# A change to a kernel

A Trainium2 kernel in raw Bass for eight cores. Each change is traced through the code before it is run; then its result is given, and at the end why.

## The inputs

From the reference program:

~~~python
kernel_name = 'mk_sandwich_d1_jaxref_2048_504ff4'
def setup_inputs(seed: int = 0):
    np.random.seed(seed)
    _w = jnp.asarray
    def _L0_attn_setup():
        import jax, jax.numpy as jnp
        import numpy as np
        NUM_HEADS = 16
        def _l2_normalize_complex(z):
            n = jnp.sqrt(jnp.sum(jnp.abs(z) ** 2, axis=-1, keepdims=True))
            return z / n
        key = jax.random.key(seed)
        k1, k2, k3, k4 = jax.random.split(key, 4)
        B, S, D = (4, 4096, 2048)
        scale = 1.0 / np.sqrt(D)
        return {'x': jax.random.normal(k1, (B, S, D), dtype=jnp.float32), 'W_q': jax.random.normal(k2, (D, D), dtype=jnp.float32) * scale, 'W_kv': jax.random.normal(k3, (D, D), dtype=jnp.float32) * scale, 'W_o': jax.random.normal(k4, (D, D), dtype=jnp.float32) * scale}
    _L0_attn_in = _L0_attn_setup()
    def _L0_ffn_setup():
        import jax, jax.numpy as jnp
        import numpy as np
        K = 2
        SCALING = 16.0 / 16.0
        key = jax.random.key(seed)
        ks = jax.random.split(key, 7)
        B, T, D, O, E, R = (2, 4096, 2048, 2048, 8, 16)
        return {'x': jax.random.normal(ks[0], (B, T, D), dtype=jnp.float32), 'W': jax.random.normal(ks[1], (O, D), dtype=jnp.float32) * (1.0 / np.sqrt(D)), 'b': jax.random.normal(ks[2], (O,), dtype=jnp.float32) * 0.02, 'lora_A': jax.random.normal(ks[3], (E, R, D), dtype=jnp.float32) * (1.0 / np.sqrt(D)), 'lora_B': jax.random.normal(ks[4], (E, O, R), dtype=jnp.float32) * 0.02, 'gate_w': jax.random.normal(ks[5], (E, D), dtype=jnp.float32) * 0.02, 'gate_b': jax.random.normal(ks[6], (E,), dtype=jnp.float32) * 0.02}
    _L0_ffn_in = _L0_ffn_setup()
    _d = {
        "L0_attn_x": _L0_attn_in["x"],
        "L0_attn_W_q": _L0_attn_in["W_q"],
        "L0_attn_W_kv": _L0_attn_in["W_kv"],
        "L0_attn_W_o": _L0_attn_in["W_o"],
        "L0_ffn_W": _L0_ffn_in["W"],
        "L0_ffn_b": _L0_ffn_in["b"],
        "L0_ffn_lora_A": _L0_ffn_in["lora_A"],
        "L0_ffn_lora_B": _L0_ffn_in["lora_B"],
        "L0_ffn_gate_w": _L0_ffn_in["gate_w"],
        "L0_ffn_gate_b": _L0_ffn_in["gate_b"],
    }
    _x0 = _d["L0_attn_x"]
    _d["L0_attn_x"] = jax.random.normal(jax.random.fold_in(jax.random.key(seed), 1), (8, 2048, 2048), dtype=_x0.dtype)
    del _x0
    return _d
~~~

## The kernel

This version passes the check below.

~~~python
import numpy as np
import ml_dtypes
import concourse.bass as bass
import concourse.mybir as mybir
from concourse.bass_utils import run_bass_kernel_spmd
F32 = mybir.dt.float32
BF16 = mybir.dt.bfloat16
AF = mybir.ActivationFunctionType
ALU = mybir.AluOpType
D = 2048
S = 2048
NT = 16
HD = 128
NCH = 16
NSET = 16
EPS = 1e-5
NCORES = 8
BF = ml_dtypes.bfloat16
def _host_consts():
    j = np.arange(HD)
    f = np.arange(64)
    ang = 2.0 * np.pi * (np.outer(f, j) % HD) / HD
    alt = np.where(j % 2 == 0, 1.0, -1.0)
    fwd = np.zeros((HD, HD))
    fwd[:64] = np.cos(ang) / 8.0
    fwd[64:] = -np.sin(ang) / 8.0
    fwd[0] = (1.0 + alt) / 16.0
    fwd[64] = (1.0 - alt) / 16.0
    inv = np.zeros((HD, HD))
    inv[:, :64] = np.cos(ang).T / 128.0
    inv[:, 64:] = -np.sin(ang).T / 128.0
    inv[:, 0] = (1.0 + alt) / 256.0
    inv[:, 64] = (1.0 - alt) / 256.0
    bones = np.zeros((HD, HD))
    bones[:64, :64] = 1.0
    bones[64:, 64:] = 1.0
    sgn = -np.ones((HD, 1), dtype=np.float32)
    sgn[0] = 1.0
    sgn[64] = 1.0
    return dict(phit=np.ascontiguousarray(fwd.T).astype(BF), psi=inv.astype(BF),
                bones=bones.astype(BF), ident=np.eye(HD).astype(BF), sgn=sgn)
def slot_of(s, b):
    return 2 * b + s if s < 2 else 8 + 4 * (s - 2) + b
SLOTS = [(i % 2, i // 2) for i in range(8)] + [(s, b) for s in range(2, NSET) for b in range(4)]
LAST = len(SLOTS) - 1
NPART = [8, 8, 8, 4]
def fold_w_at(s, a):
    if s < 3:
        return 8 * s + 4 * a
    if s < 11:
        return 24 + 16 * (s - 3) + 4 * a
    return 152 + 8 * (s - 11) + 4 * a
def fold_o_at(h):
    return 24 + 16 * (h // 2) + 8 + 4 * (h % 2)
FIRST_FOLDS = [4, 5, 6, 7, 0, 1, 2, 3, 4, 5, 6, 7, 4, 5, 6, 7]
NFOLD = 192
def fold_bank(n):
    return FIRST_FOLDS[n] if n < 16 else 4 + n % 3
def fold_before(n):
    for m in range(n - 1, -1, -1):
        if fold_bank(m) == fold_bank(n):
            return m
    return None
def by_dve(n):
    return n < 24 and n % 2 == 1
def copied_act(n):
    return n // 2 + 1 if n < 24 else n - 11
def copied_dve(n):
    return (n + 1) // 2
def raw_slot_w(s, a):
    return 2 * s + a if s < 2 else a
def raw_count_w(s):
    return 1 if s < 2 else s
def quarters(t):
    return [1, 0, 2, 3] if t == 15 else [0, 1, 2, 3]
def ybank(t, nn):
    return 2 * ((2 * t + nn // 2) % 4) + nn % 2
def fbank(t, nn):
    return 2 * ((2 * t + nn // 2) % 3) + nn % 2
def build_nc():
    nc = bass.Bass("TRN2", target_bir_lowering=False,
                   dynamic_dma_scratch_size=16384)
    xt_d = nc.dram_tensor("xt", [4, 128, 8192], F32, kind="ExternalInput")
    x_d = nc.dram_tensor("x", [S, D], F32, kind="ExternalInput")
    wq_d = nc.dram_tensor("wq", [D, D], F32, kind="ExternalInput")
    wkv_d = nc.dram_tensor("wkv", [D, D], F32, kind="ExternalInput")
    wot_d = nc.dram_tensor("wot", [D, D], F32, kind="ExternalInput")
    wt_d = nc.dram_tensor("wt", [D, D], F32, kind="ExternalInput")
    agw_d = nc.dram_tensor("agw", [128, NCH * 136], F32, kind="ExternalInput")
    bbt_d = nc.dram_tensor("bbt", [128, D], F32, kind="ExternalInput")
    bias_d = nc.dram_tensor("bias", [128, D], F32, kind="ExternalInput")
    gb_d = nc.dram_tensor("gb", [128, 8], F32, kind="ExternalInput")
    phit_d = nc.dram_tensor("phit", [HD, HD], BF16, kind="ExternalInput")
    psi_d = nc.dram_tensor("psi", [HD, HD], BF16, kind="ExternalInput")
    bones_d = nc.dram_tensor("bones", [HD, HD], BF16, kind="ExternalInput")
    ident_d = nc.dram_tensor("ident", [HD, HD], BF16, kind="ExternalInput")
    sgn_d = nc.dram_tensor("sgn", [HD, 1], F32, kind="ExternalInput")
    x1s_d = nc.dram_tensor("x1s", [S, D], BF16, kind="Internal")
    xns_d = nc.dram_tensor("xns", [NT, 128, D], BF16, kind="Internal")
    wos_d = nc.dram_tensor("wos", [128, 4 * 8192], BF16, kind="Internal")
    out_d = nc.dram_tensor("out", [S, D], F32, kind="ExternalOutput")
    XT = nc.alloc_sbuf_tensor("XT", [128, 32768], BF16)
    VH = nc.alloc_sbuf_tensor("VH", [128, 32768], BF16)
    WK = nc.alloc_sbuf_tensor("WK", [128, 39936], BF16)
    XTF = XT.bitcast(F32)
    WKF = WK.bitcast(F32)
    PHIT = nc.alloc_sbuf_tensor("PHIT", [HD, HD], BF16)
    PSI = nc.alloc_sbuf_tensor("PSI", [HD, HD], BF16)
    BONES = nc.alloc_sbuf_tensor("BONES", [HD, HD], BF16)
    IDENT = nc.alloc_sbuf_tensor("IDENT", [HD, HD], BF16)
    SM = nc.alloc_sbuf_tensor("SM", [128, 144], F32)
    RAW = [WK[:, i * 2048:(i + 1) * 2048] for i in range(4)]
    WF = [WK[:, 8192 + i * 4096:8192 + (i + 1) * 4096] for i in range(3)]
    KT = WK[:, 20480:24576]
    QT = WK[:, 24576:28672]
    KT2 = VH[:, 10 * 2048:12 * 2048]
    KC = WK[:, 28672:32768]
    SQ2 = [WK[:, 32768 + i * 1536:32768 + i * 1536 + 1024] for i in range(2)]
    SQS = [WK[:, 33792 + i * 1536:33792 + i * 1536 + 512] for i in range(2)]
    LNT = [WKF[:, 17920 + i * 512:17920 + (i + 1) * 512] for i in range(2)]
    INV = [WK[:, 37888 + i * 512:37888 + (i + 1) * 512] for i in range(2)]
    T1A = VH[:, 14 * 2048:16 * 2048]
    T1B = WK[:, 0:4096]
    STG = [VH[:, 12 * 2048:13 * 2048], VH[:, 13 * 2048:14 * 2048]]
    AGW = WK[:, 28672:30848]
    BBT = WK[:, 32896:34944]
    X = [WK[:, 32896:34944], WK[:, 34944:36992]]
    XN = WK[:, 36992:39040]
    XNF = WKF[:, 18496:19520]
    XB = [WK[:, 28672:30720], WK[:, 30848:32896]]
    XAS = [WK[:, 39040 + i * 128:39040 + (i + 1) * 128] for i in range(2)]
    XAST = [WK[:, 39296 + i * 128:39296 + (i + 1) * 128] for i in range(2)]
    BIAS = XTF[:, 2048:4096]
    X1R = [XT[:, 8192 + i * 2048:8192 + (i + 1) * 2048] for i in range(3)]
    Y = [XTF[:, 7168 + i * 2048:7168 + (i + 1) * 2048] for i in range(3)]
    def xb_index(t):
        return t - 13 if t >= 14 else t % 2
    def xb_uses(t):
        return 0 if t == 15 else 7 if t == 14 else t // 2
    def xpairs(t):
        n = [14336, 15424][t % 2]
        return WKF[:, n:n + 1024]
    def xb_index(t):
        return t % 2
    def xb_uses(t):
        return t // 2
    def xblocks(t):
        return XB[t % 2]
    def xn_rows(t):
        return X1R[2] if t == 0 else VH[:, t * 2048:(t + 1) * 2048]
    def xn(t, c):
        return xn_rows(t).rearrange("p (b n v) -> p b v n", b=8, v=2)[:, c // 2, c % 2, :]
    def wchunk(c, lo, hi):
        base = WK if c < 14 else XT
        off = c * 2048 if c < 14 else (c - 14) * 2048
        return base[:, off + lo:off + hi]
    SGN = SM[:, 0:1]
    EPSC = SM[:, 1:2]
    ZERO = SM[:, 2:3]
    SUM = [SM[:, 3 + i:4 + i] for i in range(2)]
    NMEAN = [SM[:, 5 + i:6 + i] for i in range(2)]
    ST = SM[:, 8:32]
    MV = SM[:, 32:34]
    LV = SM[:, 34:35]
    RS = SM[:, 35:36]
    NMR = SM[:, 36:37]
    ST3 = SM[:, 40:64]
    MV3 = SM[:, 64:66]
    LV3 = SM[:, 66:67]
    RS3 = SM[:, 67:68]
    GBB = SM[:, 72:80]
    LG = SM[:, 80:88]
    M8 = SM[:, 88:96]
    EX = SM[:, 96:104]
    W8 = SM[:, 104:112]
    NM1 = SM[:, 112:113]
    GS = SM[:, 113:114]
    GR = SM[:, 114:115]
    PS = nc.alloc_psum_tensor("PS", [128, 4096], F32)
    PSB = PS.bitcast(BF16)
    def bank(b, lo=0, hi=512):
        return PS[:, b * 512 + lo:b * 512 + hi]
    def spec(s):
        if s == 2:
            return KT2
        return KT if s % 2 == 0 else QT
    def spec_block(s, b):
        return spec(s).rearrange("p (r t) -> p r t", r=2)[:, :, b * 512:(b + 1) * 512]
    def sem(name):
        return nc.alloc_semaphore(name)
    d_phit, d_bones, d_sgn = sem("d_phit"), sem("d_bones"), sem("d_sgn")
    d_psi, d_ident, d_gb = sem("d_psi"), sem("d_ident"), sem("d_gb")
    d_raw = [sem("d_raw%d" % i) for i in range(4)]
    d_xt = [[sem("d_xt%d_%d" % (b, k)) for k in range(NPART[b])] for b in range(4)]
    d_stg = [[sem("d_stg%d%d" % (i, r)) for r in range(2)] for i in range(2)]
    d_wo = [sem("d_wo%d" % i) for i in range(4)]
    d_x = [sem("d_x%d" % i) for i in range(2)]
    d_w = [sem("d_w%d" % i) for i in range(16)]
    d_agw, d_bbt, d_bias = sem("d_agw"), sem("d_bbt"), sem("d_bias")
    d_x1s = [sem("d_x1s%d" % i) for i in range(2)]
    d_x1r = [sem("d_x1r%d" % i) for i in range(3)]
    d_xns = [sem("d_xns%d" % i) for i in range(2)]
    d_xn = [sem("d_xn%d" % i) for i in range(NT)]
    d_out = [sem("d_out%d" % i) for i in range(3)]
    d_fin = [sem("d_fin%d" % i) for i in range(4)]
    folded = sem("pe_folded")
    projected = sem("pe_projected")
    normed = sem("pe_normed")
    multiplied = sem("pe_multiplied")
    headed = sem("pe_headed")
    turned = sem("pe_turned")
    fed = sem("pe_fed")
    summed = sem("act_summed")
    copied_a = sem("act_copied")
    evacuated = sem("act_evacuated")
    logged = sem("act_logged")
    inverted = sem("act_inverted")
    rstd_y = sem("act_rstd_y")
    rstd_x = sem("act_rstd_x")
    rstd_f = sem("act_rstd_f")
    exped = sem("act_exped")
    turned_out = sem("act_turned_out")
    shifted = sem("act_shifted")
    eps_set = sem("dve_eps_set")
    centered = sem("dve_centered")
    copied_d = sem("dve_copied")
    squared = sem("dve_squared")
    scaled = sem("dve_scaled")
    scanned = sem("dve_scanned")
    qt_used = sem("dve_qt_used")
    vh_made = sem("dve_vh_made")
    var_y = sem("dve_var_y")
    x1_half = sem("dve_x1_half")
    var_x = sem("dve_var_x")
    xn_made = sem("dve_xn_made")
    turned_x = sem("dve_turned_x")
    maxed = sem("dve_maxed")
    gated = sem("dve_gated")
    added = sem("dve_added")
    var_f = sem("dve_var_f")
    nmr_made = sem("dve_nmr_made")
    finished = sem("dve_finished")
    def gpsimd_program(e):
        def load_w(s, a):
            i = raw_slot_w(s, a)
            if s == 2:
                e.wait_ge(folded, fold_w_at(0, a) + 4)
            elif s > 2:
                e.wait_ge(folded, fold_w_at(s - 1, a) + 4)
            src = wkv_d if s % 2 == 0 else wq_d
            h = 2 * (s // 2) + a
            e.dma_start(RAW[i], src.ap()[h * 128:(h + 1) * 128, :]).then_inc(d_raw[i], 16)
        def load_o(h):
            i = 2 + h % 2
            e.wait_ge(folded, fold_w_at(1, h) + 4 if h < 2 else fold_o_at(h - 2) + 4)
            e.dma_start(RAW[i], wot_d.ap()[h * 128:(h + 1) * 128, :]).then_inc(d_raw[i], 16)
        def load_xt(b):
            w = 8192 // NPART[b]
            for k in range(NPART[b]):
                e.dma_start(XT[:, b * 8192 + k * w:b * 8192 + (k + 1) * w],
                            xt_d.ap()[b, :, k * w:(k + 1) * w]).then_inc(d_xt[b][k], 16)
        def load_xn(t):
            e.wait_ge(d_xns[xb_index(t)], 64 * (xb_uses(t) + 1))
            e.dma_start(xn_rows(t), xns_d.ap()[t]).then_inc(d_xn[t], 16)
        for s in range(2):
            for a in range(2):
                load_w(s, a)
        load_xt(0)
        load_xt(1)
        load_w(2, 0)
        load_w(2, 1)
        load_xt(2)
        load_xt(3)
        load_w(3, 0)
        load_w(3, 1)
        load_o(0)
        load_o(1)
        for s, b in SLOTS[8:]:
            if b < 2 and s + 2 < NSET:
                load_w(s + 2, b)
            if b >= 2 and s <= 8:
                load_o(2 * (s - 2) + b)
        e.wait_ge(vh_made, 16)
        e.wait_ge(projected, LAST + 1)
        e.wait_ge(normed, LAST + 1)
        e.wait_ge(inverted, LAST + 1)
        for t in range(2):
            e.dma_start(X[t], x_d.ap()[t * 128:(t + 1) * 128, :]).then_inc(d_x[t], 16)
        for t in range(1, NT):
            if t < 15:
                e.dma_start(wchunk(t - 1, 0, 2048),
                            wt_d.ap()[(t - 1) * 128:t * 128, :]).then_inc(d_w[t - 1], 16)
            if t == 15:
                e.wait_ge(multiplied, 4 * 15 + 2)
                for c in (14, 15):
                    e.dma_start(wchunk(c, 0, 2048),
                                wt_d.ap()[c * 128:(c + 1) * 128, :]).then_inc(d_w[c], 16)
            if t + 1 < NT:
                u = t + 1
                e.wait_ge(d_x1s[u % 2], 16 * (u // 2))
                e.wait_ge(xn_made, u - 1)
                e.dma_start(X[u % 2], x_d.ap()[u * 128:(u + 1) * 128, :]).then_inc(d_x[u % 2], 16)
        e.wait_ge(multiplied, 64)
        load_xn(1)
        e.wait_ge(d_x1s[0], 16 * 8)
        e.wait_ge(xn_made, 15)
        e.dma_start(BBT, bbt_d.ap()).then_inc(d_bbt, 16)
        e.wait_ge(d_xns[0], 64 * 8)
        e.dma_start(AGW, agw_d.ap()).then_inc(d_agw, 16)
        for t in range(2, NT):
            load_xn(t)
    def sync_program(e):
        e.dma_start(PHIT[:, :], phit_d.ap()).then_inc(d_phit, 16)
        e.dma_start(BONES[:, :], bones_d.ap()).then_inc(d_bones, 16)
        e.wait_ge(d_xt[0][NPART[0] - 1], 16)
        e.dma_start(SGN, sgn_d.ap()).then_inc(d_sgn, 16)
        e.dma_start(PSI[:, :], psi_d.ap()).then_inc(d_psi, 16)
        e.dma_start(IDENT[:, :], ident_d.ap()).then_inc(d_ident, 16)
        e.dma_start(GBB, gb_d.ap()).then_inc(d_gb, 16)
        for h in range(16):
            p, a = h // 2, h % 2
            e.wait_ge(copied_a, copied_act(fold_o_at(h) + 3))
            dst = wos_d.ap().rearrange("q (n c i) -> q n c i", n=4, c=16)
            src = STG[a].rearrange("q (n i) -> q n i", n=4)
            for r in range(2):
                e.dma_start(dst[a * 64:(a + 1) * 64, :, 2 * p + r, :],
                            src[r * 64:(r + 1) * 64]).then_inc(d_stg[a][r], 16)
        for a in range(2):
            for r in range(2):
                e.wait_ge(d_stg[a][r], 16 * 8)
        for nn in range(4):
            e.wait_ge(projected, slot_of(15, nn) + 1)
            e.dma_start(XT[:, nn * 8192:(nn + 1) * 8192],
                        wos_d.ap()[:, nn * 8192:(nn + 1) * 8192]).then_inc(d_wo[nn], 16)
        def store_xn(t):
            e.wait_ge(turned_x, t + 1)
            for a in range(4):
                e.dma_start(xns_d.ap()[t].rearrange("(i q) (b a n) -> a i q b n", q=4, b=8, a=4)[a],
                            xblocks(t).rearrange("p (q b n) -> p q b n", q=4, b=8)[32 * a:32 * a + 32]).then_inc(d_xns[xb_index(t)], 16)
        def load_x1(t):
            e.wait_ge(d_x1s[t % 2], 16 * (t // 2 + 1))
            if t >= 3:
                e.wait_ge(finished, t - 2)
            e.dma_start(X1R[t % 3], x1s_d.ap()[t * 128:(t + 1) * 128, :]).then_inc(d_x1r[t % 3], 16)
        for t in range(NT):
            e.wait_ge(x1_half, 2 * t + 2)
            e.dma_start(x1s_d.ap()[t * 128:(t + 1) * 128, :], X[t % 2]).then_inc(d_x1s[t % 2], 16)
            store_xn(t)
        e.dma_start(BIAS, bias_d.ap()).then_inc(d_bias, 16)
        for k in range(2):
            load_x1(k)
        e.wait_ge(headed, 1)
        e.wait_ge(fed, 4)
        load_x1(2)
        for t in range(NT - 1):
            e.wait_ge(finished, t + 1)
            e.dma_start(out_d.ap()[t * 128:(t + 1) * 128, :], Y[t % 3]).then_inc(d_out[t % 3], 16)
            if t + 3 < NT:
                load_x1(t + 3)
        for ch in range(4):
            cs = slice(ch * 512, (ch + 1) * 512)
            e.wait_ge(finished, 16 + ch)
            e.dma_start(out_d.ap()[15 * 128:16 * 128, cs], Y[0][:, cs]).then_inc(d_fin[ch], 16)
        for k in range(3):
            e.wait_ge(d_out[k], 16 * 5)
        for ch in range(4):
            e.wait_ge(d_fin[ch], 16)
    def scalar_program(e):
        def sum_raw(s, a):
            i = raw_slot_w(s, a)
            e.wait_ge(d_raw[i], 16 * raw_count_w(s))
            k = 2 * s + a
            e.activation(RAW[i], RAW[i], AF.Identity, accum_out=SUM[k % 2]).then_inc(summed, 1)
        def copy_w(s, a, g):
            n = fold_w_at(s, a) + g
            e.wait_ge(folded, n + 1)
            if s >= 3 and g == 0:
                e.wait_ge(projected, slot_of(s - 3, 3) + 1)
            src = bank(fold_bank(n)).rearrange("p (c r f) -> p c r f", c=4, r=2)
            dst = WF[s % 3].rearrange("p (c r a f) -> p c r a f", c=16, r=2, a=2)[:, 4 * g:4 * g + 4, :, a, :]
            e.activation(dst, src, AF.Identity).then_inc(copied_a, 1)
        def copy_o(h, nn):
            n = fold_o_at(h) + nn
            e.wait_ge(folded, n + 1)
            if h >= 2 and nn == 0:
                for r in range(2):
                    e.wait_ge(d_stg[h % 2][r], 16 * (h // 2))
            e.activation(STG[h % 2][:, nn * 512:(nn + 1) * 512], bank(fold_bank(n)),
                         AF.Identity).then_inc(copied_a, 1)
        def evacuate(i):
            s, b = SLOTS[i]
            bk = 2 * (i % 2)
            e.wait_ge(projected, i + 1)
            if b == 0 and s >= 4 and s % 2 == 0:
                e.wait_ge(scanned, s // 2)
            if b == 0 and s >= 3 and s % 2 == 1:
                e.wait_ge(qt_used, s // 2)
            e.activation(spec_block(s, b), PS[:, bk * 512:(bk + 2) * 512].rearrange("p (r t) -> p r t", r=2),
                         AF.Identity).then_inc(evacuated, 1)
        def invert(i):
            e.wait_ge(normed, i + 1)
            e.activation(LNT[i % 2], bank(7), AF.Ln).then_inc(logged, 1)
            e.drain()
            if i >= 2:
                e.wait_ge(scaled, i - 1)
            e.activation(INV[i % 2], LNT[i % 2], AF.Exp, scale=-0.5).then_inc(inverted, 1)
        e.wait_ge(eps_set, 1)
        e.activation(LV, EPSC, AF.Ln)
        sum_raw(0, 0)
        for k in range(3):
            sum_raw((k + 1) // 2, (k + 1) % 2)
            for g in (0, 2):
                copy_w(k // 2, k % 2, g)
        for b in range(4):
            i0, i1 = 2 * b, 2 * b + 1
            if b >= 1:
                evacuate(i0 - 1)
            if b == 2:
                for g in (0, 2):
                    copy_w(2, 0, g)
                sum_raw(2, 1)
            if b == 0:
                for g in (0, 2):
                    copy_w(1, 1, g)
            else:
                invert(i0 - 2)
                if b == 2:
                    for g in (0, 2):
                        copy_w(2, 1, g)
                invert(i1 - 2)
            evacuate(i0)
            if b == 1:
                sum_raw(2, 0)
            if b == 3:
                sum_raw(3, 0)
                invert(i0)
        for i, (s, b) in enumerate(SLOTS):
            if s < 2:
                continue
            fold = b < 2 and s + 1 < NSET
            evacuate(i - 1)
            if b >= 2 and s <= 9:
                h = 2 * (s - 2) + b - 2
                copy_o(h, 0)
                copy_o(h, 1)
                if b == 3 and s + 2 < NSET:
                    sum_raw(s + 2, 0)
                copy_o(h, 2)
                invert(i - 1)
                copy_o(h, 3)
            elif fold and i == 8:
                copy_w(s + 1, b, 0)
                sum_raw(s + 1, 1)
                copy_w(s + 1, b, 1)
                copy_w(s + 1, b, 2)
                invert(i - 1)
                copy_w(s + 1, b, 3)
            elif fold:
                copy_w(s + 1, b, 0)
                copy_w(s + 1, b, 1)
                if b == 0:
                    sum_raw(s + 1, 1)
                copy_w(s + 1, b, 2)
                invert(i - 1)
                copy_w(s + 1, b, 3)
            else:
                if b == 3 and s + 2 < NSET:
                    sum_raw(s + 2, 0)
                invert(i - 1)
        evacuate(LAST)
        invert(LAST)
        for t in range(NT):
            e.wait_ge(var_y, t + 1)
            e.activation(LV, MV[:, 1:2], AF.Ln, bias=EPSC)
            e.drain()
            e.activation(RS, LV, AF.Exp, scale=-0.5).then_inc(rstd_y, 1)
            if t == 14:
                e.wait_ge(multiplied, 4 * 15 + 1)
                e.wait_ge(d_xns[0], 64)
                e.dma_start(xn_rows(0), xns_d.ap()[0]).then_inc(d_xn[0], 16)
            e.wait_ge(var_x, t + 1)
            e.activation(LV3, MV3[:, 1:2], AF.Ln, bias=EPSC)
            e.drain()
            e.activation(RS3, LV3, AF.Exp, scale=-0.5).then_inc(rstd_x, 1)
        def gate(t):
            e.wait_ge(maxed, t + 1)
            e.activation(EX, LG, AF.Exp, bias=NM1).then_inc(exped, 1)
        def turn(t):
            e.wait_ge(turned, t + 1)
            if t >= 2:
                e.wait_ge(fed, 4 * (t - 2) + 4)
            e.activation(XAST[t % 2], PSB[:, 7 * 1024:7 * 1024 + 128], AF.Identity).then_inc(turned_out, 1)
        def rstd(t):
            e.wait_ge(var_f, t + 1)
            e.activation(LV, MV[:, 1:2], AF.Ln, bias=EPSC)
            e.drain()
            e.activation(RS, LV, AF.Exp, scale=-0.5).then_inc(rstd_f, 1)
        gate(0)
        turn(0)
        for t in range(NT):
            if t + 1 < NT:
                gate(t + 1)
            rstd(t)
            if t + 1 < NT:
                turn(t + 1)
        e.wait_ge(nmr_made, 1)
        e.wait_ge(d_x1r[0], 16 * 6)
        for ch in range(1, 4):
            cs = slice(ch * 512, (ch + 1) * 512)
            e.activation(X1R[0][:, cs], X1R[0][:, cs], AF.Identity, bias=NMR).then_inc(shifted, 1)
    def vector_program(e):
        def center(s, a):
            i = raw_slot_w(s, a)
            k = 2 * s + a
            e.wait_ge(summed, k + 1)
            e.tensor_scalar_mul(NMEAN[k % 2], SUM[k % 2], -1.0 / D)
            e.drain()
            e.tensor_scalar(RAW[i], RAW[i], NMEAN[k % 2], None, ALU.add).then_inc(centered, 1)
        def copy_w(s, a, g):
            n = fold_w_at(s, a) + g
            e.wait_ge(folded, n + 1)
            src = bank(fold_bank(n)).rearrange("p (c r f) -> p c r f", c=4, r=2)
            dst = WF[s % 3].rearrange("p (c r a f) -> p c r a f", c=16, r=2, a=2)[:, 4 * g:4 * g + 4, :, a, :]
            e.tensor_copy(dst, src).then_inc(copied_d, 1)
        def square(i):
            s, b = SLOTS[i]
            src = spec_block(s, b)
            sq = SQ2[i % 2]
            e.wait_ge(evacuated, i + 1)
            if i >= 2:
                e.wait_ge(normed, i - 1)
            e.tensor_mul(sq.rearrange("p (r t) -> p r t", r=2), src, src)
            e.drain()
            e.tensor_add(SQS[i % 2], sq[:, 0:512], sq[:, 512:1024]).then_inc(squared, 1)
        def normalize(i):
            t = spec_block(*SLOTS[i])
            inv = INV[i % 2][:, None, :].broadcast_to([128, 2, 512])
            e.wait_ge(inverted, i + 1)
            e.tensor_mul(t, t, inv).then_inc(scaled, 1)
            e.drain()
        def scan(p, r):
            part = slice(r * 2048, (r + 1) * 2048)
            op = e.tensor_tensor_scan(KC[:, part], spec(2 * p)[:, part], ZERO.broadcast_to([128, 2048]),
                                      0.0, ALU.add, ALU.add)
            if r == 1:
                op.then_inc(scanned, 1)
                e.drain()
        def product_re(p):
            t1 = T1A if p < 7 else T1B
            lo, hi = t1[:, 0:2048], t1[:, 2048:4096]
            e.tensor_mul(t1, QT, KC)
            e.drain()
            if p == 0:
                e.wait_ge(d_sgn, 16)
            if p == 6:
                for a in range(2):
                    for r in range(2):
                        e.wait_ge(d_stg[a][r], 16 * 8)
            e.tensor_scalar(hi, hi, SGN, None, ALU.mult)
            e.drain()
            e.tensor_add(VH[:, 2 * p * 2048:(2 * p + 1) * 2048], lo, hi).then_inc(vh_made, 1)
            e.drain()
        def product_im(p):
            t1 = T1A if p < 7 else T1B
            lo, hi = t1[:, 0:2048], t1[:, 2048:4096]
            e.tensor_mul(lo, QT[:, 0:2048], KC[:, 2048:4096])
            e.tensor_mul(hi, QT[:, 2048:4096], KC[:, 0:2048]).then_inc(qt_used, 1)
            e.drain()
            e.tensor_add(VH[:, (2 * p + 1) * 2048:(2 * p + 2) * 2048], lo, hi).then_inc(vh_made, 1)
            e.drain()
        e.memset(ZERO, 0.0)
        e.memset(EPSC, EPS).then_inc(eps_set, 1)
        center(0, 0)
        for k in range(3):
            center((k + 1) // 2, (k + 1) % 2)
            for g in (1, 3):
                copy_w(k // 2, k % 2, g)
        for b in range(4):
            i0, i1 = 2 * b, 2 * b + 1
            if b >= 1:
                square(i0 - 1)
            if b == 2:
                for g in (1, 3):
                    copy_w(2, 0, g)
                center(2, 1)
            if b == 0:
                for g in (1, 3):
                    copy_w(1, 1, g)
            else:
                normalize(i0 - 2)
                if b == 2:
                    for g in (1, 3):
                        copy_w(2, 1, g)
                normalize(i1 - 2)
            square(i0)
            if b == 1:
                center(2, 0)
            if b == 3:
                center(3, 0)
        for i, (s, b) in enumerate(SLOTS):
            if s < 2:
                continue
            square(i - 1)
            normalize(i - 2)
            if b == 0 and s + 1 < NSET:
                center(s + 1, 1)
            if b == 3 and s + 2 < NSET:
                center(s + 2, 0)
            if i == 8:
                scan(0, 0)
            elif i == 9:
                scan(0, 1)
            elif i == 10:
                product_re(0)
            elif i == 11:
                product_im(0)
            elif b == 1 and s % 2 == 1:
                scan(s // 2, 0)
            elif b == 2 and s % 2 == 1:
                scan(s // 2, 1)
            elif b == 1:
                product_re(s // 2 - 1)
            elif b == 2:
                product_im(s // 2 - 1)
        square(LAST)
        normalize(LAST - 1)
        normalize(LAST)
        product_re(7)
        product_im(7)
        for t in range(NT):
            x = X[t % 2]
            for k, nn in enumerate(quarters(t)):
                e.wait_ge(multiplied, 4 * t + k + 1)
                e.bn_stats(ST[:, 6 * nn:6 * nn + 6], bank(ybank(t, nn)))
            e.drain()
            e.bn_aggr(MV, ST).then_inc(var_y, 1)
            e.wait_ge(rstd_y, t + 1)
            e.scalar_tensor_tensor(NMR, MV[:, 0:1], -1.0, RS, ALU.mult, ALU.mult)
            e.drain()
            e.wait_ge(d_x[t % 2], 16 * (t // 2 + 1))
            e.tensor_scalar(x, x, NMR, None, ALU.add)
            e.drain()
            for half in range(2):
                b0 = ybank(t, 2 * half)
                hs = slice(half * 1024, (half + 1) * 1024)
                e.scalar_tensor_tensor(x[:, hs], PS[:, b0 * 512:(b0 + 2) * 512], RS, x[:, hs],
                                       ALU.mult, ALU.add).then_inc(x1_half, 1)
            e.drain()
            for ch in range(4):
                e.bn_stats(ST3[:, 6 * ch:6 * ch + 6], x[:, ch * 512:(ch + 1) * 512])
            e.drain()
            e.bn_aggr(MV3, ST3).then_inc(var_x, 1)
            e.wait_ge(rstd_x, t + 1)
            e.tensor_scalar(XN, x, MV3[:, 0:1], RS3, ALU.subtract, ALU.mult).then_inc(xn_made, 1)
            if t >= 2:
                e.wait_ge(d_xns[xb_index(t)], 64 * xb_uses(t))
            e.drain()
            e.transpose(xpairs(t), XNF).then_inc(turned_x, 1)
        def gate(t):
            e.wait_ge(headed, t + 1)
            if t == 0:
                e.wait_ge(d_gb, 16)
            e.tensor_add(LG, bank(6, 128, 136), GBB)
            e.drain()
            e.max(M8, LG)
            e.drain()
            e.tensor_scalar_mul(NM1, M8[:, 0:1], -1.0).then_inc(maxed, 1)
            e.wait_ge(exped, t + 1)
            e.scalar_tensor_tensor(W8, LG, M8[:, 1:2], EX, ALU.is_ge, ALU.mult, accum_out=GS)
            e.drain()
            e.reciprocal(GR, GS)
            e.drain()
            if t >= 2:
                e.wait_ge(turned, t - 1)
            e.scalar_tensor_tensor(XAS[t % 2].rearrange("p (a b) -> p a b", a=8),
                                   bank(6, 0, 128).rearrange("p (a b) -> p a b", a=8), GR,
                                   W8[:, :, None].broadcast_to([128, 8, 16]), ALU.mult,
                                   ALU.mult).then_inc(gated, 1)
        def add_bias(t, half):
            b0 = fbank(t, 2 * half)
            y = Y[t % 3][:, half * 1024:(half + 1) * 1024]
            e.wait_ge(fed, 4 * t + 2 * half + 2)
            if t == 0:
                e.wait_ge(d_bias, 16)
            if t >= 3:
                e.wait_ge(d_out[t % 3], 16 * (t // 3))
            e.tensor_add(y, PS[:, b0 * 512:(b0 + 2) * 512],
                         BIAS[:, half * 1024:(half + 1) * 1024]).then_inc(added, 1)
            e.drain()
            for k in range(2):
                ch = 2 * half + k
                e.bn_stats(ST[:, 6 * ch:6 * ch + 6], y[:, k * 512:(k + 1) * 512])
        def finish(t):
            y, x1 = Y[t % 3], X1R[t % 3]
            e.drain()
            e.bn_aggr(MV, ST).then_inc(var_f, 1)
            e.wait_ge(rstd_f, t + 1)
            e.scalar_tensor_tensor(NMR, MV[:, 0:1], -1.0, RS, ALU.mult, ALU.mult)
            e.drain()
            e.wait_ge(d_x1r[t % 3], 16 * (t // 3 + 1))
            e.tensor_scalar(x1, x1, NMR, None, ALU.add)
            e.drain()
            e.scalar_tensor_tensor(y, y, RS, x1, ALU.mult, ALU.add).then_inc(finished, 1)
        gate(0)
        for t in range(NT - 1):
            add_bias(t, 0)
            gate(t + 1)
            add_bias(t, 1)
            finish(t)
        add_bias(15, 0)
        y, x1 = Y[0], X1R[0]
        for ch in (2, 3):
            cs = slice(ch * 512, (ch + 1) * 512)
            e.wait_ge(fed, 4 * 15 + ch + 1)
            e.tensor_add(y[:, cs], bank(fbank(15, ch)), BIAS[:, cs])
            e.drain()
            e.bn_stats(ST[:, 6 * ch:6 * ch + 6], y[:, cs])
        e.drain()
        e.bn_aggr(MV, ST).then_inc(var_f, 1)
        e.wait_ge(rstd_f, 16)
        e.scalar_tensor_tensor(NMR, MV[:, 0:1], -1.0, RS, ALU.mult, ALU.mult).then_inc(nmr_made, 1)
        e.drain()
        e.wait_ge(d_x1r[0], 16 * 6)
        e.tensor_scalar(x1[:, 0:512], x1[:, 0:512], NMR, None, ALU.add)
        e.drain()
        for ch in range(4):
            cs = slice(ch * 512, (ch + 1) * 512)
            if ch > 0:
                e.wait_ge(shifted, ch)
            e.scalar_tensor_tensor(y[:, cs], y[:, cs], RS, x1[:, cs], ALU.mult, ALU.add).then_inc(finished, 1)
    def tensor_program(e):
        def free_fold_bank(n):
            m = fold_before(n)
            if m is None:
                return
            if by_dve(m):
                e.wait_ge(copied_d, copied_dve(m))
            else:
                e.wait_ge(copied_a, copied_act(m))
        def fold_w(s, a, g):
            n = fold_w_at(s, a) + g
            i = raw_slot_w(s, a)
            b = fold_bank(n)
            if g == 0:
                e.wait_ge(centered, 2 * s + a + 1)
            free_fold_bank(n)
            for k in range(4):
                c = 4 * g + k
                op = e.matmul(bank(b, k * 128, (k + 1) * 128), RAW[i][:, c * 128:(c + 1) * 128],
                              PHIT[:, :], start=True, stop=True)
            op.then_inc(folded, 1)
        def fold_o(h, nn):
            n = fold_o_at(h) + nn
            i = 2 + h % 2
            if nn == 0:
                e.wait_ge(d_raw[i], 16 * (2 + h // 2))
            if h == 0 and nn == 0:
                e.wait_ge(d_psi, 16)
            free_fold_bank(n)
            e.matmul(bank(fold_bank(n)), PSI[:, :], RAW[i][:, nn * 512:(nn + 1) * 512],
                     start=True, stop=True).then_inc(folded, 1)
        def spin(b, count):
            for _ in range(count):
                e.matmul(bank(b, 0, 128), PHIT[:, :], PHIT[:, :], start=True, stop=True)
        def project(i, r, c):
            s, b = SLOTS[i]
            op = e.matmul(bank(2 * (i % 2) + r), WF[s % 3][:, c * 256 + r * 128:c * 256 + (r + 1) * 128],
                          XT[:, b * 8192 + c * 512:b * 8192 + (c + 1) * 512],
                          start=(c == 0), stop=(c == NCH - 1))
            if (r, c) == (1, NCH - 1):
                op.then_inc(projected, 1)
        def begin_slot(i):
            s, b = SLOTS[i]
            if b == 0:
                n = fold_w_at(s, 1) + 3
                if by_dve(n):
                    e.wait_ge(copied_a, copied_act(n - 1))
                    e.wait_ge(copied_d, copied_dve(n))
                else:
                    e.wait_ge(copied_a, copied_act(n))
            if i >= 2:
                e.wait_ge(evacuated, i - 1)
        def part(i, k):
            b = SLOTS[i][1]
            m = NCH // NPART[b]
            if k == 0:
                begin_slot(i)
            if i % 2 == 0:
                e.wait_ge(d_xt[b][k], 16)
            for c in range(k * m, (k + 1) * m):
                for r in range(2):
                    project(i, r, c)
        def norm(i):
            e.wait_ge(squared, i + 1)
            if i == 0:
                e.wait_ge(d_bones, 16)
                e.wait_ge(copied_d, copied_dve(15))
            else:
                e.wait_ge(logged, i)
            e.matmul(bank(7), BONES[:, :], SQS[i % 2], start=True, stop=True).then_inc(normed, 1)
        e.wait_ge(d_phit, 16)
        spin(0, 128)
        for k in range(3):
            for g in range(4):
                fold_w(k // 2, k % 2, g)
            if k == 0:
                spin(0, 36)
            if k == 1:
                e.wait_ge(copied_a, copied_act(0))
                spin(4, 36)
        for b in range(4):
            i0, i1 = 2 * b, 2 * b + 1
            n = NPART[b]
            lag = 3 if b == 0 else 1
            if b == 2:
                for g in range(4):
                    fold_w(2, 0, g)
            for k in range(n):
                part(i0, k)
                if b == 0 and k == 1:
                    for g in range(4):
                        fold_w(1, 1, g)
                if b >= 1 and k == 0:
                    norm(i0 - 2)
                if k >= lag:
                    part(i1, k - lag)
                if b >= 1 and k == n // 2 - 1:
                    norm(i1 - 2)
                if b == 2 and k == 2:
                    for g in range(4):
                        fold_w(2, 1, g)
            for k in range(n - lag, n):
                part(i1, k)
            if b == 3:
                norm(i0)
        for i, (s, b) in enumerate(SLOTS):
            if s < 2:
                continue
            begin_slot(i)
            fold = b < 2 and s + 1 < NSET
            first, step = (14, 5) if i == 8 else (4, 8)
            for r in range(2):
                for c in range(NCH):
                    project(i, r, c)
                    done = r * NCH + c + 1
                    g = (done - first) // step
                    at_fold = done == first + step * g and 0 <= g < 4
                    if fold and at_fold:
                        fold_w(s + 1, b, g)
                    if b >= 2 and s <= 9 and at_fold:
                        fold_o(2 * (s - 2) + b - 2, g)
                    if done == 24:
                        norm(i - 1)
        def multiply(t, nn, chunks):
            bk = ybank(t, nn)
            for c in chunks:
                op = e.matmul(bank(bk), VH[:, c * 2048 + t * 128:c * 2048 + (t + 1) * 128],
                              XT[:, nn * 8192 + c * 512:nn * 8192 + (c + 1) * 512],
                              start=(c == 0), stop=(c == NCH - 1))
            if c == NCH - 1:
                op.then_inc(multiplied, 1)
        e.wait_ge(evacuated, LAST)
        e.wait_ge(d_wo[0], 16)
        e.wait_ge(vh_made, 14)
        multiply(0, 0, range(14))
        norm(LAST)
        e.wait_ge(d_wo[1], 16)
        multiply(0, 1, range(14))
        e.wait_ge(evacuated, LAST + 1)
        e.wait_ge(d_wo[2], 16)
        multiply(0, 2, range(14))
        e.wait_ge(copied_a, copied_act(NFOLD - 1))
        multiply(1, 0, range(14))
        e.wait_ge(d_wo[3], 16)
        multiply(0, 3, range(14))
        e.wait_ge(vh_made, 15)
        multiply(0, 0, [14])
        e.wait_ge(vh_made, 16)
        multiply(0, 0, [15])
        for nn in range(1, 4):
            multiply(0, nn, [14, 15])
        for t in range(1, NT):
            for k, nn in enumerate(quarters(t)):
                u = 2 * t + nn // 2
                if u >= 4 and k % 2 == 0:
                    e.wait_ge(x1_half, u - 3)
                if t == 1 and nn == 0:
                    multiply(1, 0, [14, 15])
                else:
                    multiply(t, nn, range(NCH))
                if t == 1 and nn == 1:
                    e.wait_ge(logged, LAST + 1)
        def head(t):
            if t == 0:
                e.wait_ge(d_agw, 16)
                e.wait_ge(x1_half, 32)
            else:
                e.wait_ge(gated, t)
            e.wait_ge(d_xn[t], 16)
            for c in range(NCH):
                op = e.matmul(bank(6, 0, 136), xn(t, c),
                              AGW[:, c * 136:(c + 1) * 136], start=(c == 0), stop=(c == NCH - 1))
            op.then_inc(headed, 1)
        def turn(t):
            e.wait_ge(gated, t + 1)
            if t == 0:
                e.wait_ge(d_ident, 16)
            if t >= 2:
                e.wait_ge(turned_out, t)
            e.transpose(PSB[:, 7 * 1024:7 * 1024 + 128], XAS[t % 2], IDENT[:, :]).then_inc(turned, 1)
        def feed(t, nn, lo=0, hi=NCH):
            u = 2 * t + nn // 2
            if nn == 0:
                e.wait_ge(d_xn[t], 16)
            if nn % 2 == 0 and lo == 0:
                if u < 3:
                    e.wait_ge(x1_half, 29 + u)
                else:
                    e.wait_ge(added, u - 2)
            for c in range(lo, hi):
                if t == 0 and nn == 0:
                    e.wait_ge(d_w[c], 16)
                e.matmul(bank(fbank(t, nn)), xn(t, c),
                         wchunk(c, nn * 512, (nn + 1) * 512), start=(c == 0), stop=False)
        def feed_low(t, nn):
            if nn == 0:
                e.wait_ge(turned_out, t + 1)
            if t == 0 and nn == 0:
                e.wait_ge(d_bbt, 16)
            e.matmul(bank(fbank(t, nn)), XAST[t % 2], BBT[:, nn * 512:(nn + 1) * 512],
                     start=False, stop=True).then_inc(fed, 1)
        feed(0, 0, 0, 14)
        feed(0, 1, 0, 14)
        feed(0, 0, 14, 16)
        feed(0, 1, 14, 16)
        feed(0, 2)
        feed(0, 3)
        head(0)
        feed(1, 0)
        turn(0)
        feed(1, 1)
        for nn in range(4):
            feed_low(0, nn)
        head(1)
        feed(1, 2)
        turn(1)
        feed(1, 3)
        for nn in range(4):
            feed_low(1, nn)
        head(2)
        for t in range(2, NT):
            for half in range(2):
                feed(t, 2 * half)
                if half == 0:
                    turn(t)
                feed(t, 2 * half + 1)
                feed_low(t, 2 * half)
                feed_low(t, 2 * half + 1)
                if half == 0 and t + 1 < NT:
                    head(t + 1)
    with nc.Block("main") as blk:
        @blk.sync
        def _(e):
            sync_program(e)
        @blk.gpsimd
        def _(e):
            gpsimd_program(e)
        @blk.scalar
        def _(e):
            scalar_program(e)
        @blk.vector
        def _(e):
            vector_program(e)
        @blk.tensor
        def _(e):
            tensor_program(e)
    return nc
_cached = {}
def _get_nc():
    if "nc" not in _cached:
        _cached["nc"] = build_nc()
    return _cached["nc"]
def by_blocks(w):
    return w.reshape(4, 8, 32, 2, -1).transpose(1, 3, 2, 0, 4).reshape(D, -1)
def make_in_maps(inputs):
    cs = _host_consts()
    W_q = np.asarray(inputs["L0_attn_W_q"], dtype=np.float32)
    W_kv = np.asarray(inputs["L0_attn_W_kv"], dtype=np.float32)
    W_o = np.asarray(inputs["L0_attn_W_o"], dtype=np.float32)
    W = np.asarray(inputs["L0_ffn_W"], dtype=np.float32)
    b = np.asarray(inputs["L0_ffn_b"], dtype=np.float32)
    lA = np.asarray(inputs["L0_ffn_lora_A"], dtype=np.float32)
    lB = np.asarray(inputs["L0_ffn_lora_B"], dtype=np.float32)
    gw = np.asarray(inputs["L0_ffn_gate_w"], dtype=np.float32)
    gb = np.asarray(inputs["L0_ffn_gate_b"], dtype=np.float32)
    x = np.asarray(inputs["L0_attn_x"], dtype=np.float32)
    wot = np.ascontiguousarray(W_o.T)
    wt = np.ascontiguousarray(by_blocks(W.T))
    A_allT = lA.reshape(128, D).T
    comb = np.concatenate([by_blocks(A_allT).reshape(NCH, 128, 128),
                           by_blocks(gw.T).reshape(NCH, 128, 8)], axis=2)
    agw = np.ascontiguousarray(comb.transpose(1, 0, 2)).reshape(128, NCH * 136)
    bbt = np.ascontiguousarray(lB.transpose(0, 2, 1)).reshape(128, D)
    bias = np.ascontiguousarray(np.broadcast_to(b[None, :], (128, D)))
    gbb = np.ascontiguousarray(np.broadcast_to(gb[None, :], (128, 8)))
    shared = dict(wq=np.ascontiguousarray(W_q), wkv=np.ascontiguousarray(W_kv),
                  wot=wot, wt=wt, agw=agw, bbt=bbt, bias=bias, gb=gbb, **cs)
    in_maps = []
    for core in range(NCORES):
        m = dict(shared)
        m["x"] = np.ascontiguousarray(x[core])
        m["xt"] = np.ascontiguousarray(
            x[core].reshape(4, 512, NCH, 128).transpose(0, 3, 2, 1)).reshape(4, 128, 8192)
        in_maps.append(m)
    return in_maps
def kernel(**inputs):
    nc = _get_nc()
    in_maps = make_in_maps(inputs)
    res = run_bass_kernel_spmd(nc, in_maps, core_ids=list(range(NCORES)))
    out = np.stack([np.asarray(r["out"], dtype=np.float32)
                    for r in res.results], axis=0)
    return out
~~~

## The check

Each version is built for the chip and then run in the instruction-level simulator with its race detector on. The run must end, and the outputs must be finite and agree with the reference within bounds. A version can fail by a data race, a semaphore race, a deadlock, NaN or inf, wrong values, a read of memory that it has not written, or a refusal by the build. The simulator fills memory that was never written with NaN and refuses most reads of bytes that still belong to an earlier tile. The race detector takes semaphore waits and drains, with what follows from them, as order. Queue order serves between TensorE's matmuls and transposes, except in the row-tile case below; on another engine it does not order a compute instruction's write after an earlier compute instruction's read, whatever the distance. It also counts as data races, when nothing orders them, two engines on one PSUM bank and 32-partition quadrant, reads included; two matmuls from different row tiles of one tiling mode into one bank and quadrant; and two Pool instructions in which different Q7 cores both read or both write the same 16 partitions, the cores being counted from each operand's start partition. A wait on an engine's compute instruction covers its earlier compute instructions. Most reads of SBUF or PSUM bytes last written under another tensor's name are refused, padding included.

## Change 1, to the kernel above

~~~diff
--- before.py
+++ after.py
@@ -127,6 +127,7 @@
     X = [WK[:, 32896:34944], WK[:, 34944:36992]]
     XN = WK[:, 36992:39040]
     XNF = WKF[:, 18496:19520]
+    AGV = VH[:, 0:16384].rearrange("p (r n) -> p r n", r=8)[:, :, 0:272]
     XB = [WK[:, 28672:30720], WK[:, 30848:32896]]
     XAS = [WK[:, 39040 + i * 128:39040 + (i + 1) * 128] for i in range(2)]
     XAST = [WK[:, 39296 + i * 128:39296 + (i + 1) * 128] for i in range(2)]
@@ -147,7 +148,7 @@
     def xblocks(t):
         return XB[t % 2]
     def xn_rows(t):
-        return X1R[2] if t == 0 else VH[:, t * 2048:(t + 1) * 2048]
+        return X1R[2] if t == 0 else VH[:, (t + 7) % 16 * 2048:((t + 7) % 16 + 1) * 2048]
     def xn(t, c):
         return xn_rows(t).rearrange("p (b n v) -> p b v n", b=8, v=2)[:, c // 2, c % 2, :]
     def wchunk(c, lo, hi):
@@ -218,6 +219,7 @@
     rstd_y = sem("act_rstd_y")
     rstd_x = sem("act_rstd_x")
     rstd_f = sem("act_rstd_f")
+    agw_home = sem("act_agw_home")
     exped = sem("act_exped")
     turned_out = sem("act_turned_out")
     shifted = sem("act_shifted")
@@ -300,14 +302,21 @@
                 e.wait_ge(d_x1s[u % 2], 16 * (u // 2))
                 e.wait_ge(xn_made, u - 1)
                 e.dma_start(X[u % 2], x_d.ap()[u * 128:(u + 1) * 128, :]).then_inc(d_x[u % 2], 16)
+            if t == 10:
+                e.wait_ge(multiplied, 4 * 2 + 4)
+                e.dma_start(AGV, agw_d.ap().rearrange("p (r n) -> p r n", r=8)).then_inc(d_agw, 16)
         e.wait_ge(multiplied, 64)
         load_xn(1)
         e.wait_ge(d_x1s[0], 16 * 8)
         e.wait_ge(xn_made, 15)
         e.dma_start(BBT, bbt_d.ap()).then_inc(d_bbt, 16)
-        e.wait_ge(d_xns[0], 64 * 8)
-        e.dma_start(AGW, agw_d.ap()).then_inc(d_agw, 16)
         for t in range(2, NT):
+            if t == 2:
+                e.wait_ge(d_bias, 16)
+            if t >= 4:
+                e.wait_ge(headed, t - 2)
+            if t == 9:
+                e.wait_ge(agw_home, 1)
             load_xn(t)
     def sync_program(e):
         e.dma_start(PHIT[:, :], phit_d.ap()).then_inc(d_phit, 16)
@@ -495,6 +504,9 @@
             e.activation(LV, MV[:, 1:2], AF.Ln, bias=EPSC)
             e.drain()
             e.activation(RS, LV, AF.Exp, scale=-0.5).then_inc(rstd_f, 1)
+        e.wait_ge(d_agw, 16)
+        e.wait_ge(d_xns[0], 64 * 8)
+        e.activation(AGW.rearrange("p (r n) -> p r n", r=8), AGV, AF.Identity).then_inc(agw_home, 1)
         gate(0)
         turn(0)
         for t in range(NT):
@@ -896,10 +908,12 @@
                 e.wait_ge(x1_half, 32)
             else:
                 e.wait_ge(gated, t)
+                e.wait_ge(agw_home, 1)
             e.wait_ge(d_xn[t], 16)
             for c in range(NCH):
                 op = e.matmul(bank(6, 0, 136), xn(t, c),
-                              AGW[:, c * 136:(c + 1) * 136], start=(c == 0), stop=(c == NCH - 1))
+                              AGV[:, c // 2, (c % 2) * 136:(c % 2 + 1) * 136] if t == 0
+                              else AGW[:, c * 136:(c + 1) * 136], start=(c == 0), stop=(c == NCH - 1))
             op.then_inc(headed, 1)
         def turn(t):
             e.wait_ge(gated, t + 1)
~~~

### Trace

1. The hunks in order.
 - New `AGV`: blocks 0..7 of `VH`, the first 272 columns of each 2048-column block.
 - `xn_rows(t)` for t>0 moves to VH block (t+7)%16.
 - New semaphore `agw_home`.
 - Pool: the `agw_d` load goes to `AGV` at t==10, after a wait on `multiplied`. The late AGW load and its `d_xns[0]` wait are removed.
 - Pool load loop: new waits on `d_bias`, `headed` and `agw_home`.
 - ScalarE: a copy AGV -> AGW before `gate(0)`.
 - TensorE: `head(0)` reads AGV; later heads wait for `agw_home` and read AGW.

2. Shape of AGV. `agw_d` is [128, 2176] and 8*272 = 2176, so both sides of the DMA are [128, 8, 272]. Chunk c starts at column c*136 = (c//2)*272 + (c%2)*136. `AGV[:, c // 2, (c % 2) * 136:(c % 2 + 1) * 136]` gives c=0 row 0 columns 0..135, c=7 row 3 columns 136..271, and c=15 row 7 columns 136..271. The indices agree with the old AGW layout. The DMA casts F32 to BF16 and is issued from Pool, which the Trainium skill's DMA page requires for a cast. Partitions come from dim 0, and the later steps stay inside VH's row.

3. Does the AGV write hit stationary operands still needed? `multiply` reads `VH[:, c * 2048 + t * 128:c * 2048 + (t + 1) * 128]`. Columns 0..271 of a block belong to t=0 (0..127), t=1 (128..255) and t=2 (256..383, of which 256..271 overlap). The wait is `e.wait_ge(multiplied, 4 * 2 + 4)`, that is 12. Tile 0 makes four increments (after its chunk-15 matmuls), tile 1 four and tile 2 four. PE completes matmuls in order, so 12 means tiles 0..2 are finished. From t=3 the reads begin at column 384, beyond 271. The VectorE writes of VH are covered by the earlier Pool `e.wait_ge(vh_made, 16)`. Columns 272..383 are not written. No overlap remains.

4. Could that wait stall Pool? At t=10 Pool has just passed `xn_made` >= u-1 = 10 with u=11. That already implies VectorE consumed tile 9, so `multiplied` is at least 40. The wait of 12 is met at once.

5. Who still uses AGV when the relocated rows land? The mapping runs t=1 -> 8, t=2 -> 9, t=8 -> 15, t=9 -> 0, t=10 -> 1, t=15 -> 6. Each block is used once, and block 7 gets no row. Rows 1..8 live in blocks 8..15, clear of AGV. Their loads follow `e.wait_ge(multiplied, 64)`, so all reads by `multiply` are over. STG (blocks 12, 13), KT2 (10, 11) and T1A (14, 15) are earlier uses. Their VectorE work ends before `vh_made` reaches 16, and the STG stores are waited for in `product_re(6)`, which precedes that count.
 For t=9 into block 0, AGV has two readers: PE `head(0)` and the ScalarE copy. Pool waits `headed` >= 7 at t=9, beyond the first head, and `agw_home` >= 1, which fires when the copy completes. Loads t=10..15 stand after both waits on the same queue. Both readers are closed.

6. The copy into AGW. AGW is WK 28672:30848; XB[0] is WK 28672:30720, and `xpairs(0)` writes the same bytes via WKF 14336:15360. The store DMAs reading XB[0] are for even t: eight stores of four DMAs at 16 each, 512 in all. ScalarE waits `d_xns[0]` >= 64*8 = 512, so every such read has landed. The last even transpose (t=14) precedes its store through `turned_x`. Columns 30720:30848 were last KC, touched only by VectorE before the transposes, hence covered by that chain. XB[1] begins at 30848 and wchunk 13 ends at 28672, so neither is touched.
 The source is covered by `e.wait_ge(d_agw, 16)`. A ScalarE `Identity` from bf16 SBUF to bf16 SBUF preserves the values, and the 3-D views have equal shapes [128, 8, 272].

7. Reads of AGW and AGV by PE. `head(0)` waits `d_agw` 16 and reads AGV; PE and ScalarE reading the same SBUF together is no conflict. `head(1)` waits `agw_home` 1 and reads AGW, with later heads behind the same wait. All writes were under WK and VH, the names the reads use. No PSUM bank changes: bank 6 still follows `x1_half` 32 or `gated`.

8. What did the removed Pool wait on `d_xns[0]` 512 also protect? It stood before `load_xn(2)` and later. Each `load_xn(t)` has its own `e.wait_ge(d_xns[xb_index(t)], 64 * (xb_uses(t) + 1))`: t=2 waits d_xns[0] >= 128, t=3 d_xns[1] >= 128, t=14 d_xns[0] >= 512, t=15 d_xns[1] >= 512. Can t=4's increments help meet t=2's count? The transpose of t=4 waits `d_xns[0]` >= 64*2 before it makes blocks to store, so t=4's store starts only after 128 is complete. No ambiguous semaphore value arises. BBT has its own waits on `d_x1s[0]` and `xn_made`, both kept.

9. Is there a cycle through the new waits? `d_bias`: sync issues BIAS after store 15, which needs only `turned_x` 16, whose inputs (X loads, wchunks) Pool issued earlier. ScalarE reaches the copy after t=15 of its rstd loop; `d_xns[0]` 512 needs sync's store of t=14 only. Then `gate(0)` waits for `head(0)`, which does not wait for `agw_home`. `feed(0)` needs d_xn[0], issued by ScalarE at t==14 before the copy. `feed(1, 0)` needs d_xn[1], issued by Pool before `d_bias`. `feed_low(0)` needs `d_bbt`, also issued before it.

10. The `headed` waits: Pool issues t=2 and t=3 with no wait on a head. t=4 waits `headed` 2, that is head(1), needing d_xn[1], `gated` 1 and `agw_home`. A middle trip, t=9, waits 7, head(6), which runs inside tile 5 and needs d_xn[6], loaded three trips earlier. The last, t=15, waits 13, head(12), needing d_xn[12]. PE always has rows t-2 and t-1 already issued. VectorE's `gated` for those heads depends on earlier `fed` and `finished`, and sync's x1 loads do not depend on Pool's later loads. No cycle.

11. X1R[2] for row 0 is unchanged: ScalarE loads it at t==14, and `load_x1(2)` still waits `headed` 1 and `fed` 4, after every read of tile 0. The extra semaphore adds one to the total, and no SBUF is allocated.

12. Weighing: every new write has a wait on its earlier users, and each new read has its producer's semaphore. The riskiest access is the AGV DMA into VH while `multiply` still runs; `e.wait_ge(multiplied, 4 * 2 + 4)`, with tile 3 starting at column 384, closes it. The next is row 9 over AGV, closed by `headed` and `agw_home`. The forecast is that the version passes.

Verdict before the run: it passes the check (chance of passing: 92 in 100).

### Result

The version passed the check.

## Why change 1 passed

A near version failed with a data race:

~~~text
RaceCondition: Single-core race (core 0)
READ(VH) without proper synchronization with prior op WRITE(VH) that updates d_xn1 to 16, but this READ only waited on d_xn1 >= 0. The prior op is SDMA packets on SWDGE queue 0 (qPoolDynamic) engines 0,1,2,3,4,5,6,7,8,9,10,11,12,13,14,15 (#109 on engine 0).
Prior Instruction I-508 :  PL DMACopy out=[dt.bfloat16@VH_set+2048:[[32768, 128], [1, 2048]]] in=[dt.bfloat16@xns_set+262144:[[2048, 128], [1, 2048]]] queue=qPoolDynamic mode=Copy oob_is_err=True cce_op=AluOpType.bypass single_packet=False ant_dge_precooked=False  update:S[d_xn1]+=16
[cut]
~~~

From that version to this one:

~~~diff
--- before.py
+++ after.py
@@ -149,5 +149,5 @@
         return XB[t % 2]
     def xn_rows(t):
-        return X1R[2] if t == 0 else VH[:, t * 2048:(t + 1) * 2048]
+        return X1R[2] if t == 0 else VH[:, (t + 7) % 16 * 2048:((t + 7) % 16 + 1) * 2048]
     def xn(t, c):
         return xn_rows(t).rearrange("p (b n v) -> p b v n", b=8, v=2)[:, c // 2, c % 2, :]
@@ -316,4 +316,6 @@
             if t >= 4:
                 e.wait_ge(headed, t - 2)
+            if t == 9:
+                e.wait_ge(agw_home, 1)
             load_xn(t)
     def sync_program(e):
~~~

The riskiest point is that the agw rows rest in `VH` while normalized rows are reloaded there. `AGV` takes columns 0 to 271 of blocks 0 to 7, and both `head(0)` and the ScalarE copy into `AGW` read it. Pool issues `load_xn(1)` right after `e.wait_ge(multiplied, 64)`, and no wait there covers either reader.

The line that keeps this right is `VH[:, (t + 7) % 16 * 2048:((t + 7) % 16 + 1) * 2048]`. Rows 1 to 8 go to blocks 8 to 15. Row 9 is the first to enter `AGV`'s blocks, at block 0. There `e.wait_ge(headed, t - 2)` asks for 7, which covers `head(0)` and also `head(1)`, which itself waits for `agw_home`.

The near version put row t in block t. Its message names the write `VH_set+2048`, length 2048, updating `d_xn1`: row 1 over block 1, where chunks 2 and 3 of agw lie. The reader is cut, but the code leaves only `head(0)` or the copy: the `multiply` reads end before this write, and tile 1's own reads wait for `d_xn[1]`. The deciding rule is the check's: conflicting accesses of a DMA and an engine's instruction need a semaphore wait or drain, with what follows, between them. On a chip (not run) the overwritten LoRA A and gate weights could give wrong data, not only a report.

The trace in hindsight. The forecast was right, and step 5 decided it: the block map, with the waits before row 9. Step 9 is loose in "needs sync's store of t=14 only": 512 is eight even-tile stores, each four DMAs of 16; t=14 is just the last of them. Step 9 is false in naming the wchunks as inputs of `turned_x`: only `feed` reads them, and the transposes depend on the X loads and the `multiply` results. Its conclusion of no cycle stands. Step 12 ranks the `AGV` load first, whereas the near run failed at the row 1 reload, which step 5 had closed. The pass settles the simulator's doubts about order and deadlock; it settles nothing about a chip.

To carry over. When a buffer is parked early in memory that a later loop reloads, map each trip to its block and check that the first trip to enter the parked bytes waits for every reader, even those added on other engines.
